# A change to a kernel

A Trainium2 kernel in raw Bass. Each change is traced through the code before it is run; then its result is given, and at the end why.

## The inputs

The reference program's inputs, by name, type and shape:

~~~text
L0_attn_x: float32 [32, 256, 128]
L0_attn_W_in: float32 [512, 128]
L0_attn_conv_w: float32 [256, 1, 4]
L0_attn_conv_b: float32 [256]
L0_attn_W_x: float32 [288, 256]
L0_attn_W_dt: float32 [256, 256]
L0_attn_b_dt: float32 [256]
L0_attn_A_log: float32 [256, 16]
L0_attn_D: float32 [256]
L0_attn_W_out: float32 [128, 256]
L0_ffn_w_gate: float32 [128, 8]
L0_ffn_w1: float32 [8, 128, 256]
L0_ffn_w3: float32 [8, 128, 256]
L0_ffn_w2: float32 [8, 256, 128]
~~~

## The kernel

This version passes the check below. Parts that the changes do not touch are left out, as marked.

~~~python
import concourse.bass as bass
from concourse import mybir
from contextlib import ExitStack
F32 = mybir.dt.float32
F32R = mybir.dt.float32r
I32 = mybir.dt.int32
U32 = mybir.dt.uint32
ALU = mybir.AluOpType
ACT = mybir.ActivationFunctionType
AX_X = mybir.AxisListType.X
P = 128
BATCH, SEQ, D = 32, 256, 128
TOKENS = BATCH * SEQ
TILES = TOKENS // P
GROUP = 512
GROUPS = TOKENS // GROUP
GT = GROUP // P
SPG = GROUP // SEQ
INNER, STATE, TAPS = 256, 16, 4
HALVES = INNER // P
# ... lines 21 to 24 left out
FULL = PAIRS // SLOTS - 1
MIXED = EXPERTS // 2
MOE_TILES = FULL + MIXED + 1
# ... lines 28 to 38 left out
STEPS_A = 12
EXP_CAP = 40.0
SLOT3 = 3
REGION = TOKENS + SLOTS
CHUNKS = ((0, 1), (1, 3))
# ... lines 44 to 49 left out
STORED = (STEPS_A - 2) // 2
SUMS = ((6, 7), (0, 1, 2, 3, 4, 5))
EARLY = (6, 7)
# ... lines 53 to 59 stand in the diff
    yt_dram = nc.dram_tensor("moe_out", (PAIRS, D), F32, kind="Internal").ap()
    ctx = ExitStack()
    with ctx:
        def sb(name, shape, dt=F32):
            return ctx.enter_context(nc.sbuf_tensor(name, shape, dt))
        def pb(name):
            return ctx.enter_context(nc.psum_tensor(name, [P, 2 * GROUP], F32))
        def sem(name):
            return ctx.enter_context(nc.semaphore(name))
        xacc = sb("xacc", [P, TILES, D])
        xnT = sb("xnT", [P, TOKENS])
        xn = sb("xn", [P, TILES * ROW])
# ... lines 72 to 78 stand in the diff
        bdt = sb("bdt", [P, HALVES])
        dsk = sb("dsk", [P, HALVES])
        dsk8 = sb("dsk8", [P, HALVES])
        wg = sb("wg", [P, EXPERTS])
        ident = sb("ident", [P, P])
# ... lines 84 to 86 left out
        dst_u = sb("dst_u", [P, MOE_TILES, GT], U32)
# ... lines 88 to 96 left out
        acc = sb("acc", [P, HALVES, GROUP])
        xc = sb("xc", [P, SLOT3, HALVES, GROUP])
        sz = sb("sz", [P, SLOT3, HALVES, GROUP])
        ebuf = sb("ebuf", [P, HALVES, GROUP])
        th = sb("th", [P, HALVES, GROUP])
        al = sb("al", [P, HALVES, GROUP])
        gbuf = sb("gbuf", [P, HALVES, GROUP])
# ... lines 104 to 110 stand in the diff
        wlox = sb("wlox", [P, 2 * HID], F32R)
        xhi = sb("xhi", [P, 2, SLOTS], F32R)
# ... lines 113 to 124 left out
        def flat(t):
            return t.rearrange("p a b -> p (a b)")
# ... lines 127 to 150 left out
        eid_f = flat(al[:, :, :])[:, 920:920 + ENTRIES]
        row_f = flat(al[:, :, :])[:, 960:960 + ENTRIES]
        pad_f = flat(al[:, :, :])[:, 1008:1016]
        st = flat(gbuf[:, :, :])[:, 0:QT * 6].rearrange("p (j s) -> p j s", s=6)
        mv = flat(gbuf[:, :, :])[:, 128:256].rearrange("p (q j s) -> p q j s", q=QUARTERS, s=2)
        var = flat(gbuf[:, :, :])[:, 256:320].rearrange("p (q j) -> p q j", q=QUARTERS)
        rst = flat(gbuf[:, :, :])[:, 320:384].rearrange("p (q j) -> p q j", q=QUARTERS)
        lnv = flat(gbuf[:, :, :])[:, 384:448].rearrange("p (q j) -> p q j", q=QUARTERS)
        nrt = flat(gbuf[:, :, :])[:, 448:448 + QT]
        rstd = sb("rstd", [P, QUARTERS, QT])
        shift = sb("shift", [P, QUARTERS, QT])
        def je(t):
# ... lines 163 to 169 stand in the diff
        inc = je(sz[:, 2, 1, :])
        m1 = gbuf[:, 1, 0:64]
# ... lines 172 to 175 left out
        cmp_m = flat(xc[:, 2, :, :])[:, 0:EXPERTS * STEPS_T].rearrange("p (e m) -> p e m", e=EXPERTS)
        cmp_t = flat(xc[:, 2, :, :])[:, 256:256 + ENTRIES * BINS].rearrange("p (t e) -> p t e", e=BINS)
        cmp_s = flat(y2[:, :, :])[:, 0:ENTRIES * BINS].rearrange("p (t e) -> p t e", e=BINS)
        tail = flat(xc[:, 2, :, :])[:, 896:896 + ENTRIES]
        at_t = flat(xc[:, 2, :, :])[:, 936:936 + ENTRIES]
        odd = flat(xc[:, 2, :, :])[:, 976:976 + ENTRIES]
        PA, PB, PC, PD = pb("PA"), pb("PB"), pb("PC"), pb("PD")
# ... lines 183 to 188 left out
        s_cst = sem("s_cst")
# ... lines 190 to 209 left out
        s_slot = sem("s_slot")
        s_eid = sem("s_eid")
        s_tab = sem("s_tab")
        s_scat = sem("s_scat")
        s_xr = sem("s_xr")
# ... lines 215 to 220 stand in the diff
        s_sz = sem("s_sz")
        s_u = sem("s_u")
        s_g = sem("s_g")
        s_abs = sem("s_abs")
        s_exp = sem("s_exp")
        s_ln = sem("s_ln")
# ... lines 227 to 233 stand in the diff
        s_add = sem("s_add")
        s_w13 = [sem(f"s_w13_{b}") for b in range(2)]
# ... lines 236 to 252 left out
        s_yc = sem("s_yc")
# ... lines 254 to 301 left out
        def _(sp):
# ... lines 303 to 316 left out
            sp.dma_start(cw[:, :, :], conv_w.rearrange("(c p) o k -> p c (o k)", p=P)).then_inc(s_wld, 16)
            sp.dma_start(cb[:, :], conv_b.rearrange("(c p) -> p c", p=P)).then_inc(s_wld, 16)
# ... lines 319 to 367 left out
            for e in range(EXPERTS):
                row = entry(pad_i, e, EXPERTS * REGION - SLOTS)
                sp.dma_start(xs_dram[bass.ds(row, SLOTS), :].rearrange("(j p) d -> p j d", p=P),
                             zrow[:, :, :].broadcast_to([P, GT, ROW])).then_inc(s_fill, 16)
# ... lines 372 to 378 left out
            sp.wait_ge(s_xp, 12)
# ... lines 380 to 406 left out
            held = {t + 2: load_up_last(t + 2, t % 2)}
# ... lines 408 to 412 left out
            for k in STORES:
                sp.wait_ge(s_got[k], 16 * TOP_K)
                sp.wait_ge(s_add, 2 * k + 3)
                at = slice(k * BLOCK, (k + 1) * BLOCK)
# ... lines 417 to 422 left out
            sp.wait_ge(s_store, 16 * (len(STORES) + len(last)))
        @block.gpsimd
# ... lines 425 to 430 stand in the diff
            gp.iota(iot[:, 0:STEPS_T], [[SUB, STEPS_T]], base=0, channel_multiplier=0).then_inc(s_cst, 1)
            gp.iota(iot[:, 128:128 + EXPERTS], [[-1, EXPERTS]], base=EXPERTS, channel_multiplier=0).then_inc(s_cst, 1)
            gp.iota(iot[:, 256:256 + FULL], [[2, FULL]], base=0, channel_multiplier=0).then_inc(s_cst, 1)
            gp.iota(iot[:, 256 + FULL:256 + ENTRIES], [[1, 2 * MIXED + 1]], base=0, channel_multiplier=0).then_inc(s_cst, 1)
            gp.iota(iot[:, 320:320 + EXPERTS], [[REGION, EXPERTS]], base=0, channel_multiplier=0).then_inc(s_cst, 1)
            gp.iota(iot[:, 136:136 + STORED * BLOCK], [[TOP_K * P * BLOCK, STORED], [P, BLOCK]], base=0,
                    channel_multiplier=1).then_inc(s_cst, 1)
# ... lines 438 to 444 stand in the diff
                             base=0, pattern=[[-1, P]], channel_multiplier=1).then_inc(s_cst, 1)
            gp.tensor_copy(thr, iot[:, 0:STEPS_T]).then_inc(s_con, 1)
# ... lines 447 to 462 left out
            for g in ROWS_P:
                normalise(g)
                if g == 6:
                    gp.wait_ge(s_wld, 16 * 10)
                    for k in range(TAPS):
                        gp.tensor_scalar(tap_raw[:, k, :], win_raw[:, 0, :], cw[:, 0, k:k + 1], None, ALU.mult).then_inc(s_tapw, 1)
            def follow(i):
                if 21 <= i < 32:
                    gp.wait_ge(s_dve, TABLES_AT - 2 + 2 * (i - 21))
                elif 32 <= i < 34:
                    gp.wait_ge(s_cv, 3)
                elif i == 34:
                    gp.wait_ge(s_cv, 4)
                elif i == 35:
                    gp.wait_ge(s_taps, 2)
                elif 36 <= i < 38:
                    gp.wait_ge(s_dt, 1)
                elif i == 38:
                    gp.wait_ge(s_cv, 5)
                elif i >= 39:
                    gp.wait_ge(s_ch, min(1 + (i - 39) * CHAIN // 9, (STEPS_A - 2) * CHAIN))
            for n, (q0, qn) in enumerate(CHUNKS):
                gp.wait_ge(s_slot, n + 1)
# ... lines 486 to 495 left out
            for t in range(MOE_TILES):
                gp.wait_ge(s_dst, t + 1)
                gp.wait_ge(s_yc, t + 1)
                for j in range(slots(t) // P):
                    if j == 1:
                        gp.wait_ge(s_h1, min(t + 3, MOE_TILES))
                    elif j == 2:
                        gp.wait_ge(s_h3, min(t + 3, MOE_TILES))
                    elif j == 3:
                        gp.wait_ge(s_T, min(t + 4, MOE_TILES))
                    gp.indirect_dma_start(yt_dram, bass.IndirectOffsetOnAxis(ap=dst_u[:, t, j:j + 1], axis=0),
                                          yo[t % OUTS][:, j, :], None, bounds_check=PAIRS - 1, oob_is_err=False).then_inc(s_ys[t % OUTS], 16)
            for b in range(OUTS):
                gp.wait_ge(s_ys[b], 16 * sum(slots(t) // P for t in range(b, MOE_TILES, OUTS)))
# ... lines 510 to 523 left out
        def _(pe):
            def setup(r):
# ... lines 526 to 533 left out
                elif r == 3:
                    pe.wait_ge(s_wcp, 2)
                    pe.wait_ge(s_tapw, TAPS)
                    for k in range(TAPS):
                        last = pe.transpose(PB[:, k * P:(k + 1) * P], tap_raw[:, k, :], ident[:, :])
                elif r == 1:
                    pe.wait_ge(s_wcp, 3)
                    for ib in range(2):
                        pe.transpose(PB[:, ib * P:(ib + 1) * P], wo_raw[:, ib * P:(ib + 1) * P], ident[:, :])
                    for n, rows in enumerate((wxB, wxC)):
                        for ib in range(2):
                            at = 512 + (n * 2 + ib) * P
                            last = pe.matmul(PB[:, at:at + P], rows[:, ib * P:(ib + 1) * P], inv16, start=True, stop=True)
                else:
                    pe.wait_ge(s_wcp, 5)
                    for ib in range(2):
                        for kb in range(2):
# ... lines 551 to 557 stand in the diff
                q = g * GT // QT
                if q >= 2:
                    pe.wait_ge(s_lcp, q - 1)
                for j in range(GT * g, GT * g + GT):
                    at = logits_at(q) + (j - q * QT) * EXPERTS
                    last = pe.matmul(PC[:, at:at + P], xnT[:, j * P:(j + 1) * P],
                                     wg[:, :].unsqueeze(1).broadcast_to([P, P // EXPERTS, EXPERTS]),
                                     start=True, stop=True)
                last.then_inc(s_lg, 1)
            def ranks(n):
                q0, qn = CHUNKS[n]
                pe.wait_ge(s_msk, choices(n))
                m = msk[:, q0 * QT:(q0 + qn) * QT, :].rearrange("p j e -> p (j e)")
                at, to = q0 * QT * EXPERTS, (q0 + qn) * QT * EXPERTS
                pe.matmul(PD[:, at:to], tri, m, start=True, stop=True).then_inc(s_rk, 1)
                pe.matmul(PD[:, 512 + at:512 + to], ones_pp, m, start=True, stop=True).then_inc(s_rk, 1)
# ... lines 574 to 587 stand in the diff
                if b:
                    pe.wait_ge(s_sz, g + 1)
                else:
                    pe.wait_ge(s_add, g - 1)
                for j in range(GT):
                    for k in range(HALVES):
                        last = pe.matmul(PB[:, j * D:(j + 1) * D], y2[:, k, j * P:(j + 1) * P], WoT[:, k, :],
                                         start=(k == 0), stop=(k == 1))
                last.then_inc(s_out, 1)
            def project(g, slot, b):
                static = isinstance(g, int)
                pe.wait_ge(s_xc, g + 1)
                if not (static and g < 1):
# ... lines 601 to 603 left out
                for c_ in range(HALVES):
                    for k in range(HALVES):
                        last = pe.matmul(PC[:, c_ * GROUP:(c_ + 1) * GROUP], Wc[:, k, c_ * P:(c_ + 1) * P],
                                         xc[:, slot, k, :], start=(k == 0), stop=(k == 1))
                last.then_inc(s_u, 1)
            def source(g, at=0, n=GROUP):
                return xnT[:, bass.ds(g * GROUP + (GROUP + at), n)] if not isinstance(g, int) else \
# ... lines 611 to 619 stand in the diff
                for c_ in range(HALVES):
                    last = pe.matmul(PB[:, c_ * GROUP:(c_ + 1) * GROUP],
                                     WinT[:, INNER + c_ * P:INNER + (c_ + 1) * P], source(g), start=True, stop=True)
                last.then_inc(s_z, 1)
            def mix(g, slot, a, b, c, d):
                static = isinstance(g, int)
# ... lines 626 to 636 stand in the diff
                    if not (static and g + 1 < 1):
                        pe.wait_ge(s_sz, g + 1)
                    if d:
# ... lines 640 to 647 stand in the diff
                    pe.wait_ge(s_xnp, ROWS_P.index(g) + 1)
                elif g in ROWS_V:
# ... lines 650 to 654 left out
                for j in range(GT):
                    t = g * GT + j
                    at = (g % 2) * 512 + j * P
                    last = pe.transpose(PA[:, at:at + P], xn_row[:, t, 0:D], ident[:, :])
# ... lines 659 to 686 left out
            def transp(t, n, b, first):
# ... lines 688 to 691 left out
                for j in range(slots(t) // P):
                    last = pe.transpose(PD[:, j * P:(j + 1) * P], xs[b][:, j, 0:D], ident[:, :])
                last.then_inc(s_T, 1)
            def up(t, b, first):
                pe.wait_ge(s_wlo, t + 1)
                pe.wait_ge(s_xhi, t + 1)
                for m, (ps, free, done) in enumerate(((PA, s_sil, s_h1), (PB, s_hid, s_h3))):
                    if not first:
# ... lines 700 to 705 stand in the diff
                    out_c = [ps[:, c_ * SLOTS:(c_ + 1) * SLOTS] for c_ in range(HALVES)]
                    w_c = [slice(m * HID + c_ * P, m * HID + (c_ + 1) * P) for c_ in range(HALVES)]
# ... lines 708 to 733 left out
            def down(t, n, b, first):
# ... lines 735 to 739 left out
                if not first:
                    pe.wait_ge(s_yc, t)
                for j in range(slots(t) // P):
                    for k in range(HALVES):
                        last = pe.matmul(PD[:, 512 + j * D:512 + (j + 1) * D],
                                         hid[b][:, k * SLOTS + j * P:k * SLOTS + (j + 1) * P],
# ... lines 746 to 752 stand in the diff
            up(1, 1, False)
# ... lines 754 to 762 left out
            for t in range(2 + (FULL - 4) // 2 * 2, MOE_TILES):
# ... lines 764 to 767 left out
                if t + 1 < MOE_TILES:
                    transp(t + 1, (t + 1) // 2, (t + 1) % 2, False)
                down(t - 1, (t - 1) // 2, (t - 1) % 2, False)
            pe.wait_ge(s_sil, MOE_TILES)
            convolved(STEPS_A)
            t = MOE_TILES - 1
            down(t, t // 2, t % 2, False)
# ... lines 775 to 783 stand in the diff
                pe.wait_ge(s_y2, GROUPS + h)
                for j in range(2 * h, 2 * h + 2):
                    at = h * GROUP + j * D
                    for k in range(HALVES):
                        last = pe.matmul(PB[:, at:at + D], y2[:, k, j * P:(j + 1) * P], WoT[:, k, :],
# ... lines 789 to 791 left out
        def _(act):
            act.preload_act_table_set("natural_log_exp_and_others")
            def setup(r):
                act.wait_ge(s_wtp, (0, 3, 1, 2).index(r) + 1)
                if r == 0:
                    act.activation(WinT[:, :], PB[:, 0:512], ACT.Copy).then_inc(s_wcp, 1)
                    act.activation(wdtT, PB[:, 512:1024].rearrange("p (a b) -> p a b", a=2), ACT.Copy).then_inc(s_wcp, 1)
                elif r == 3:
                    act.activation(Wtap[:, :, :], PB[:, 0:512].rearrange("p (a b) -> p a b", a=TAPS),
                                   ACT.Copy).then_inc(s_wcp, 1)
# ... lines 802 to 808 stand in the diff
                                   ACT.Copy).then_inc(s_wcp, 1)
                    act.activation(dsk8[:, :], dsk[:, :], ACT.Copy, scale=-8.0).then_inc(s_wcp, 1)
                    act.activation(nbdt[:, :], bdt[:, :], ACT.Copy, scale=-1.0).then_inc(s_wcp, 1)
                    act.activation(bdt05[:, :], bdt[:, :], ACT.Copy, scale=0.05).then_inc(s_wcp, 1)
            def softmax_exp(n):
                q0, qn = CHUNKS[n]
                J = slice(q0 * QT, (q0 + qn) * QT)
                act.wait_ge(s_dlt, choices(n))
                act.activation(den[:, J], dlt[:, J], ACT.Exp).then_inc(s_edl, 1)
            def normalise(g):
                q = g * GT // QT
                act.wait_ge(s_shift, q + 1)
                for t in range(g * GT, (g + 1) * GT):
                    at = slice(t - q * QT, t - q * QT + 1)
                    last = act.activation(xn_row[:, t, 0:D], xacc[:, t, :], ACT.Identity,
                                          bias=shift[:, q, at], scale=rstd[:, q, at])
                last.then_inc(s_xna, 1)
            def root(q):
# ... lines 827 to 829 left out
                act.activation(rst[:, q], lnv[:, q], ACT.Exp, scale=-0.5).then_inc(s_std, 1)
            def take(g):
                act.wait_ge(s_xt, g + 1)
                act.activation(xnT[:, g * GROUP:(g + 1) * GROUP], PA[:, (g % 2) * 512:(g % 2) * 512 + 512],
                               ACT.Copy).then_inc(s_xnT, 1)
# ... lines 835 to 862 left out
            normalise(15)
# ... lines 864 to 881 stand in the diff
                static = isinstance(g, int)
                nxt = (slot + 1) % SLOT3
                def conv():
                    act.wait_ge(s_xr, g + 2)
# ... lines 886 to 898 stand in the diff
                        act.wait_ge(s_ch, g * CHAIN - 2 * CHAIN + 1)
                    for c_ in range(HALVES):
                        last = act.activation(th[:, c_, :], ebuf[:, c_, :], ACT.Tanh, scale=0.05,
                                              bias=bdt05[:, c_:c_ + 1])
                    last.then_inc(s_th, 1)
                    act.wait_ge(s_th, g)
                    if not (static and g < 2):
                        act.wait_ge(s_ch, g * CHAIN - 2 * CHAIN + 5)
                    act.activation(al[:, :, :], th[:, :, :], ACT.Copy, bias=0.5, scale=0.5).then_inc(s_al, 1)
                if c and static and g == STEPS_A:
# ... lines 909 to 913 left out
                if b:
                    act.preload_act_table_set("natural_log_exp_and_others")
                    act.wait_ge(s_u, g + 1)
                    if not (static and g < 1):
                        act.wait_ge(s_th, g)
                    for c_ in range(HALVES):
                        last = act.activation(ebuf[:, c_, :], PC[:, c_ * GROUP:(c_ + 1) * GROUP], ACT.Abs,
                                              bias=bdt[:, c_:c_ + 1])
                    last.then_inc(s_abs, 1)
                    act.wait_ge(s_abs, g + 1)
                    act.activation(ebuf[:, :, :], ebuf[:, :, :], ACT.Exp, scale=-1.0).then_inc(s_exp, 1)
                    act.wait_ge(s_exp, g + 1)
                    act.activation(ebuf[:, :, :], ebuf[:, :, :], ACT.Ln, bias=1.0).then_inc(s_ln, 1)
                    act.preload_act_table_set("silu_and_others")
# ... lines 928 to 941 stand in the diff
            def round_w(t, n, b, first):
# ... lines 943 to 945 left out
                act.activation(whi[:, b, :], w13[b], ACT.Copy).then_inc(s_whi, 1)
            def round_mixed(t, b):
# ... lines 948 to 951 left out
                act.activation(whix[:, :], w13x[m], ACT.Copy).then_inc(s_whix, 1)
# ... lines 953 to 963 left out
            def round_x(t, b):
                act.wait_ge(s_T, t + 1)
                act.activation(xhi[:, b, 0:slots(t)], PD[:, 0:slots(t)], ACT.Copy).then_inc(s_xhi, 1)
            def gate(t, first):
# ... lines 968 to 970 left out
                act.activation(halves(sil, t), halves(PA[:, :], t), ACT.Silu).then_inc(s_sil, 1)
            def tile_step(t, n, b, more):
# ... lines 973 to 975 left out
                if more and isinstance(t, int) and is_mixed(t + 1):
# ... lines 977 to 979 left out
            held = STEPS_A - 1
            mix(held, held % SLOT3, True, True, True, True, True)
            round_w(0, 0, 0, True)
            round_x(0, 0)
            act.wait_ge(s_z, held + 2)
# ... lines 985 to 992 stand in the diff
            gate(1, False)
# ... lines 994 to 1010 left out
        def _(ve):
            count = [0]
            def link(ins):
                count[0] += 1
                ins.then_inc(s_dve, 1)
                ve.wait_ge(s_dve, count[0])
            ve.sem_inc(s_add, 1)
            def spread(q, j0, j1):
                if j0 == 0:
                    ve.wait_ge(s_x[q] if q else s_x0, 16)
                for j in range(j0, j1):
                    if q == 0 and j == QT // 2:
                        ve.wait_ge(s_x[q], 16)
                    last = ve.bn_stats(st[:, j, :], xacc[:, q * QT + j, :])
                link(last)
            def variance(q):
# ... lines 1027 to 1029 left out
                ve.tensor_scalar(var[:, q], mv[:, q, :, 1], EPS, None, ALU.add).then_inc(s_var, 1)
                ve.wait_ge(s_var, q + 1)
            def factors(q):
# ... lines 1033 to 1036 left out
                ve.scalar_tensor_tensor(shift[:, q], mv[:, q, :, 0], -1.0, rstd[:, q],
                                        ALU.mult, ALU.mult).then_inc(s_shift, 1)
            def scale(g):
# ... lines 1040 to 1053 left out
            def take_logits(q):
                ve.wait_ge(s_lg, (q + 1) * QT // GT)
                at, Q = logits_at(q), slice(q * QT, (q + 1) * QT)
                ve.tensor_copy(L[:, Q, :], je(PC[:, at:at + QT * EXPERTS])).then_inc(s_lcp, 1)
# ... lines 1058 to 1060 left out
            def choose(n):
# ... lines 1062 to 1068 left out
                ve.tensor_tensor(msk[:, J, :], oh1[:, J, :], oh2[:, J, :], ALU.add).then_inc(s_msk, 1)
                ve.tensor_tensor(dlt[:, J], m2[:, J], m1[:, J], ALU.subtract).then_inc(s_dlt, 1)
            def place(n):
# ... lines 1072 to 1080 left out
                link(ve.tensor_tensor(tmp[:, J, :], tmp[:, J, :], je(PD[:, 0:512])[:, J, :], ALU.add))
                link(ve.tensor_tensor(tmp[:, J, :], tmp[:, J, :], reg0.unsqueeze(1).broadcast_to(shape), ALU.add))
                for k, oh in enumerate((oh1, oh2)):
                    link(ve.tensor_tensor(L2[:, J, :], oh[:, J, :], tmp[:, J, :], ALU.mult))
                    link(ve.reduce_sum(sf[:, k, J], L2[:, J, :], AX_X))
                ve.wait_ge(s_edl, n + 1)
                link(ve.tensor_scalar(c1[:, J], den[:, J], 1.0, None, ALU.add))
                link(ve.reciprocal(xn_row[:, J, SHARE], c1[:, J]))
                link(ve.tensor_tensor(xn_row[:, J, SHARE + 1], xn_row[:, J, SHARE], den[:, J], ALU.mult))
# ... lines 1090 to 1096 stand in the diff
                    ve.wait_ge(s_ch, g * CHAIN - CHAIN + n)
                if part == 0:
                    ve.wait_ge(s_th, g)
                    step(ve.scalar_tensor_tensor(gbuf[:, :, :], th[:, :, :], -1.0, xc[:, prv], ALU.add, ALU.mult))
                    ve.wait_ge(s_al, g)
                    step(ve.tensor_scalar(al[:, :, :], al[:, :, :], 0.01, 0.99, ALU.max, ALU.min))
# ... lines 1103 to 1109 stand in the diff
                    after(4)
                    for c_ in range(HALVES):
                        last = ve.tensor_tensor_scan(hbuf[:, c_, :], al[:, c_, :], gbuf[:, c_, :], 0.0, ALU.mult, ALU.add)
                    step(last)
                elif part == 3:
                    after(5)
                    step(ve.scalar_tensor_tensor(hbuf[:, :, :], gates[:, 1:2, :].broadcast_to([P, HALVES, GROUP]), 1.0,
                                                 hbuf[:, :, :], ALU.add, ALU.mult))
                else:
                    after(6)
                    for c_ in range(HALVES):
# ... lines 1121 to 1125 left out
                    if part == 4:
                        ve.tensor_tensor(y2[:, :, :], hbuf[:, :, :], sz[:, prv], ALU.mult).then_inc(s_y2, 1)
                    else:
                        for h in range(2):
                            at = slice(h * SEQ, (h + 1) * SEQ)
                            ve.tensor_tensor(y2[:, :, at], hbuf[:, :, at], sz[:, prv, :, at], ALU.mult).then_inc(s_y2, 1)
            def softplus(g):
                ve.wait_ge(s_ln, g + 1)
                for c_ in range(HALVES):
# ... lines 1135 to 1153 stand in the diff
                if static and (g - 2) // 2 in EARLY:
                    ve.wait_ge(s_got[(g - 2) // 2], 16 * TOP_K)
                at = bass.ds(g * GT - 2 * GT, GT) if not static else slice((g - 2) * GT, (g - 1) * GT)
                ve.tensor_tensor(xacc[:, at, :], PB[:, 0:GROUP].rearrange("p (j d) -> p j d", j=GT),
# ... lines 1158 to 1192 stand in the diff
            factors(0)
            spread(1, 0, QT)
            variance(1)
            spread(2, 0, H)
            factors(1)
            spread(2, H, QT)
            variance(2)
            spread(3, 0, QT)
# ... lines 1201 to 1252 left out
            ve.tensor_scalar(tile_r[:, :], eid_f, -1.0, float(EXPERTS), ALU.mult, ALU.add).then_inc(s_tab, 1)
            mixer(ve, mix, 0, 1)
            ve.wait_ge(s_tab, 1)
            ve.wait_ge(s_slot, len(CHUNKS))
# ... lines 1257 to 1259 left out
            def low(t, b, first):
# ... lines 1261 to 1263 left out
                ve.tensor_tensor(xlo[:, b, 0:slots(t)], PD[:, 0:slots(t)], xhi[:, b, 0:slots(t)].bitcast(F32), ALU.subtract).then_inc(s_xlo, 1)
            def glu(t, b, first):
# ... lines 1266 to 1269 left out
                ve.tensor_tensor(halves(hid[b], t), halves(sil, t), halves(PB[:, :], t), ALU.mult).then_inc(s_hid, 1)
# ... lines 1271 to 1301 left out
            def share(t, b, first):
# ... lines 1303 to 1306 left out
                ve.tensor_tensor(part[:, 0:n, :], mine[:, 0:n, :], xs[b][:, 0:n, SHARE:SHARE + TOP_K],
                                 ALU.mult).then_inc(s_part, 1)
                ve.scalar_tensor_tensor(dst_u[:, tile_at(t), 0:n], mine[:, 0:n, 1].unsqueeze(1), float(P * BLOCK),
                                        xs[b][:, 0:n, HOME].unsqueeze(1), ALU.mult, ALU.add).then_inc(s_dst, 1)
            def sum_p(t, b, first):
                ve.wait_ge(s_part, t + 1)
                if not first:
                    ve.wait_ge(s_yc, t - 1)
                n = slots(t) // P
                ve.reduce_sum(slot_p[:, b, 0:n], part[:, 0:n, :], AX_X).then_inc(s_ps, 1)
            def scale_y(t, b, ring, used):
# ... lines 1318 to 1322 left out
                ve.tensor_tensor(yo[ring][:, 0:n, :], PD[:, 512:512 + n * D].rearrange("p (j d) -> p j d", j=n),
                                 slot_p[:, b, 0:n].unsqueeze(2).broadcast_to([P, n, D]), ALU.mult).then_inc(s_yc, 1)
# ... lines 1325 to 1345 left out
            held = STEPS_A - 1
# ... lines 1347 to 1354 left out
            turns = (MOE_TILES - 1 - opening) // OUTS
# ... lines 1356 to 1362 left out
            for t in range(opening + turns * OUTS, MOE_TILES):
                static_step_v(t)
# ... lines 1365 to 1400 stand in the diff
            for part_ in range(3):
                chain(g, slot, part_)
# ... lines 1403 to 1408 stand in the diff
            for part_ in range(3):
                chain(g, slot, part_)
# ... lines 1411 to 1413 left out
            for h in range(2):
                ve.wait_ge(s_out, GROUPS + 1 + h)
                ve.wait_ge(s_got[BLOCKS - 1], 16 * TOP_K)
                at = slice(TILES - GT + 2 * h, TILES - GT + 2 * h + 2)
                ve.tensor_tensor(xacc[:, at, :], PB[:, h * (GROUP + 2 * D):h * (GROUP + 2 * D) + 2 * D].rearrange("p (j d) -> p j d", j=2),
                                 xacc[:, at, :], ALU.add).then_inc(s_add, 1)
# ... lines 1420 to 1440 left out
~~~

## The check

Each version is built for the chip and then run in the instruction-level simulator with its race detector on. The run must end, and the outputs must be finite and agree with the reference within bounds. A version can fail by a data race, a semaphore race, a deadlock, NaN or inf, wrong values, a read of memory that it has not written, or a refusal by the build. The simulator fills memory that was never written with NaN and refuses most reads of bytes that still belong to an earlier tile.

## Change 1, to the kernel above

~~~diff
--- before.py
+++ after.py
@@ -53,7 +53,10 @@
 STORES = (5, 6)
 OUTS = 8
 CHAIN = 7
+B_USED, C_USED = 4, 6
 TABLES_AT = 78
+STRIP = 32
+STRIPS = P // STRIP
 def block_kernel(nc, x, W_in, conv_w, conv_b, W_x, W_dt, b_dt, A_log, D_skip, W_out,
                  w_gate, w1, w3, w2, out):
     xs_dram = nc.dram_tensor("moe_in", (EXPERTS * REGION, ROW), F32, kind="Internal").ap()
@@ -72,7 +75,7 @@
         xn_row = xn[:, :].rearrange("p (t r) -> p t r", r=ROW)
         WinT = sb("WinT", [P, 2 * INNER])
         Wc = sb("Wc", [P, HALVES, INNER])
-        WgB = sb("WgB", [P, 4, P])
+        WgS = sb("WgS", [P, HALVES, STRIP])
         WoT = sb("WoT", [P, HALVES, D])
         cw = sb("cw", [P, HALVES, TAPS])
         cb = sb("cb", [P, HALVES])
@@ -104,7 +107,9 @@
         hbuf = sb("hbuf", [P, HALVES, GROUP])
         Wtap = sb("Wtap", [P, TAPS, P])
         y2 = sb("y2", [P, HALVES, GROUP])
-        thg = sb("thg", [P, SLOT3, 2, GROUP])
+        held_g = sb("held_g", [P, 2, GROUP])
+        lgt = sb("lgt", [P, P])
+        tg = sb("tg", [P, STRIPS, 2])
         whi = sb("whi", [P, 2, 2 * HID], F32R)
         wlo = sb("wlo", [P, 2, 2 * HID], F32R)
         whix = sb("whix", [P, 2 * HID], F32R)
@@ -163,7 +168,7 @@
             return t.rearrange("p (j e) -> p j e", e=EXPERTS)
         L = je(hbuf[:, 0, :])
         L2 = je(hbuf[:, 1, :])
-        oh1, oh2 = je(thg[:, 2, 0, :]), je(thg[:, 2, 1, :])
+        oh1, oh2 = je(held_g[:, 0, :]), je(held_g[:, 1, :])
         msk = je(y2[:, 0, :])
         tmp = je(y2[:, 1, :])
         tot = je(sz[:, 2, 0, :])
@@ -215,6 +220,7 @@
         s_xp = sem("s_xp")
         s_z = sem("s_z")
         s_tap0 = sem("s_tap0")
+        s_c0 = sem("s_c0")
         s_taps = sem("s_taps")
         s_cv = sem("s_cv")
         s_xc = sem("s_xc")
@@ -227,7 +233,10 @@
         s_dt = sem("s_dt")
         s_th = sem("s_th")
         s_al = sem("s_al")
-        s_thg = sem("s_thg")
+        s_lt = sem("s_lt")
+        s_tg = sem("s_tg")
+        s_gb = sem("s_gb")
+        s_hold = sem("s_hold")
         s_ch = sem("s_ch")
         s_y2 = sem("s_y2")
         s_out = sem("s_out")
@@ -425,6 +434,7 @@
         def _(gp):
             gp.memset(ident[:, :], 0.0).then_inc(s_cst, 1)
             gp.memset(tri, 0.0).then_inc(s_cst, 1)
+            gp.memset(WgS[:, :, :], 0.0).then_inc(s_cst, 1)
             gp.memset(ones_pp, 1.0).then_inc(s_cst, 1)
             gp.memset(inv16, 1.0 / STATE).then_inc(s_cst, 1)
             gp.memset(ones64, 1.0).then_inc(s_cst, 1)
@@ -438,7 +448,7 @@
             gp.iota(iot[:, 136 + STORED * BLOCK:136 + TILES], [[TOP_K * P * BLOCK, BLOCKS - STORED], [1, BLOCK]],
                     base=STORED * TOP_K * P * BLOCK, channel_multiplier=BLOCK).then_inc(s_cst, 1)
             gp.iota(iot[:, 200:201], [[0, 1]], base=PAIRS, channel_multiplier=1).then_inc(s_cst, 1)
-            gp.wait_ge(s_cst, 13)
+            gp.wait_ge(s_cst, 14)
             gp.affine_select(out=ident[:, :], in_=ident[:, :], compare_op=ALU.not_equal, fill=1.0,
                              base=0, pattern=[[-1, P]], channel_multiplier=1).then_inc(s_cst, 1)
             gp.affine_select(out=tri, in_=tri, compare_op=ALU.is_ge, fill=1.0,
@@ -551,7 +561,7 @@
                             last = pe.matmul(PB[:, ib * 256:(ib + 1) * 256], wx_raw[:, kb, ib * P:(ib + 1) * P],
                                              wdtT[:, kb, :], start=(kb == 0), stop=(kb == 1))
                 last.then_inc(s_wtp, 1)
-            pe.wait_ge(s_cst, 15)
+            pe.wait_ge(s_cst, 16)
             pe.wait_ge(s_wg, 16)
             def logits(g):
                 pe.wait_ge(s_xnT, g + 1)
@@ -574,14 +584,25 @@
             def gates(g, slot, b):
                 static = isinstance(g, int)
                 if not (static and g < 1):
-                    pe.wait_ge(s_thg, g)
+                    pe.wait_ge(s_ch, g * CHAIN - CHAIN + B_USED)
+                    if static and g == STEPS_A - 1:
+                        pe.wait_ge(s_hold, 1)
                 else:
                     pe.wait_ge(s_slot, len(CHUNKS))
+                for k in range(HALVES):
+                    for j in range(STRIPS):
+                        last = pe.matmul(PD[j * STRIP:(j + 1) * STRIP, 0:P], WgS[:, k, :],
+                                         xc[:, slot, k, j * P:(j + 1) * P], start=(k == 0), stop=(k == 1))
+                last.then_inc(s_g, 1)
+            def spread(g):
+                pe.wait_ge(s_tg, g)
+                if not (isinstance(g, int) and g < 2):
+                    pe.wait_ge(s_ch, g * CHAIN - 2 * CHAIN + C_USED)
                 for n in range(2):
-                    for k in range(HALVES):
-                        last = pe.matmul(PD[:, n * GROUP:(n + 1) * GROUP], WgB[:, n * 2 + k, :],
-                                         xc[:, slot, k, :], start=(k == 0), stop=(k == 1))
-                last.then_inc(s_g, 1)
+                    rows_n = PD[:, n * GROUP:(n + 1) * GROUP].rearrange("p (j b c) -> p b j c", j=STRIPS, b=STRIPS)
+                    for b in range(STRIPS):
+                        last = pe.transpose(rows_n[:, b], tg[:, b, n:n + 1].broadcast_to([P, P]), ident[:, :])
+                last.then_inc(s_gb, 1)
             def out(g, slot, b):
                 static = isinstance(g, int)
                 pe.wait_ge(s_y2, g - 1)
@@ -611,9 +632,10 @@
                     xnT[:, (g + 1) * GROUP + at:(g + 1) * GROUP + at + n]
             def convolved(g):
                 pe.matmul(PA[:, GROUP:2 * GROUP], WinT[:, P:2 * P], source(g), start=True, stop=True).then_inc(s_xr, 1)
-                pe.matmul(PA[:, SEQ:GROUP], WinT[:, 0:P], source(g, SEQ, SEQ), start=True, stop=True)
+                both = PA[:, 0:GROUP].rearrange("p (s l) -> p s l", s=SPG)
+                src = source(g).rearrange("p (s l) -> p s l", s=SPG)
                 for j in range(TAPS):
-                    last = pe.matmul(PA[:, j:SEQ], Wtap[:, TAPS - 1 - j, :], source(g, 0, SEQ - j),
+                    last = pe.matmul(both[:, :, j:SEQ], Wtap[:, TAPS - 1 - j, :], src[:, :, 0:SEQ - j],
                                      start=(j == 0), stop=(j == TAPS - 1))
                 last.then_inc(s_xp, 1)
             def gated(g):
@@ -626,11 +648,15 @@
                 if a and not (static and g == STEPS_A):
                     if not (static and g + 1 < 1):
                         pe.wait_ge(s_taps, g + 1)
-                    if static and g == 0:
-                        pe.wait_ge(s_xc, 1)
+                    pe.wait_ge(s_c0, g + 1)
                     convolved(g)
+                if c and not (static and g == STEPS_A):
+                    spread(g)
                 if d:
                     out(g, slot, b)
+                if c and static and g == STEPS_A:
+                    pe.wait_ge(s_yc, MOE_TILES)
+                    spread(g)
                 if b:
                     project(g, slot, b)
                 if a:
@@ -640,8 +666,6 @@
                         pe.wait_ge(s_add, g)
                     gated(g)
                 if b:
-                    if static and g == STEPS_A:
-                        pe.wait_ge(s_yc, MOE_TILES)
                     gates(g, slot, b)
             def rows(g, between=None):
                 if g in ROWS_P:
@@ -700,6 +724,7 @@
                         pe.wait_ge(free, t)
                     elif m == 0:
                         pe.wait_ge(s_taps, STEPS_A + 1)
+                        pe.wait_ge(s_c0, STEPS_A + 1)
                     else:
                         pe.wait_ge(s_sz, STEPS_A + 1)
                         pe.wait_ge(s_add, STEPS_A - 1)
@@ -746,7 +771,8 @@
                                          (w2x[t - FULL] if mixed and j >= GT // 2 else w2b[b])[:, k * D:(k + 1) * D],
                                          start=(k == 0), stop=(k == 1))
                 last.then_inc(s_y, 1)
-            pe.wait_ge(s_thg, STEPS_A)
+            pe.wait_ge(s_lt, STEPS_A)
+            pe.wait_ge(s_hold, 1)
             transp(0, 0, 0, True)
             up(0, 0, True)
             transp(1, 0, 1, False)
@@ -775,9 +801,11 @@
             pe.wait_ge(s_hid, MOE_TILES)
             mixer(pe, mix, STEPS_A, GROUPS - 1)
             g = GROUPS - 1
+            spread(g)
             project(g, g % SLOT3, True)
             out(g, g % SLOT3, True)
             gates(g, g % SLOT3, True)
+            spread(g + 1)
             out(g + 1, (g + 1) % SLOT3, False)
             pe.wait_ge(s_add, GROUPS)
             for h in range(2):
@@ -802,7 +830,7 @@
                 elif r == 1:
                     act.activation(WoT[:, :, :], PB[:, 0:256].rearrange("p (a b) -> p a b", a=2), ACT.Copy,
                                    scale=-0.125).then_inc(s_wcp, 1)
-                    act.activation(WgB[:, :, :], PB[:, 512:1024].rearrange("p (a b) -> p a b", a=4),
+                    act.activation(WgS[:, :, 0:2], PB[:, 512:1024].rearrange("p (n k b) -> p k n b", n=2, k=HALVES)[:, :, :, 0],
                                    ACT.Copy).then_inc(s_wcp, 1)
                 else:
                     act.activation(Wc[:, :, :], PB[:, 0:512].rearrange("p (a b) -> p a b", a=2),
@@ -864,18 +892,16 @@
             take(14)
             take(15)
             act.wait_ge(s_xr, 1)
-            act.activation(acc[:, 1, :], PA[:, GROUP:2 * GROUP], ACT.Identity, bias=cb[:, 1:2], scale=cw[:, 1, TAPS - 1:TAPS])
-            act.wait_ge(s_xp, 1)
-            act.activation(acc[:, 0, SEQ:GROUP], PA[:, SEQ:GROUP], ACT.Identity,
-                           bias=cb[:, 0:1], scale=cw[:, 0, TAPS - 1:TAPS]).then_inc(s_tap0, 1)
+            act.activation(acc[:, 1, :], PA[:, GROUP:2 * GROUP], ACT.Identity, bias=cb[:, 1:2],
+                           scale=cw[:, 1, TAPS - 1:TAPS]).then_inc(s_tap0, 1)
             setup(1)
             softmax_exp(1)
             act.preload_act_table_set("silu_and_others")
             setup(2)
+            act.wait_ge(s_xp, 1)
+            act.activation(xc[:, 0, 0, :], PA[:, 0:GROUP], ACT.Silu, bias=cb[:, 0:1]).then_inc(s_c0, 1)
             act.wait_ge(s_taps, 1)
-            act.activation(xc[:, 0, 0, 0:SEQ], PA[:, 0:SEQ], ACT.Silu, bias=cb[:, 0:1])
-            act.activation(xc[:, 0].rearrange("p a b -> p (a b)")[:, SEQ:2 * GROUP], flat(acc[:, :, :])[:, SEQ:2 * GROUP],
-                           ACT.Silu).then_inc(s_xc, 1)
+            act.activation(xc[:, 0, 1, :], acc[:, 1, :], ACT.Silu).then_inc(s_xc, 1)
             act.wait_ge(s_z, 1)
             act.activation(sz[:, 0].rearrange("p a b -> p (a b)"), PB[:, :], ACT.Silu).then_inc(s_sz, 1)
             def mix(g, slot, a, b, c, d, held=False):
@@ -886,13 +912,11 @@
                     if not (static and g + 1 < 1):
                         act.wait_ge(s_xc, g + 1)
                     act.activation(acc[:, 1, :], PA[:, GROUP:2 * GROUP], ACT.Identity,
-                                   bias=cb[:, 1:2], scale=cw[:, 1, TAPS - 1:TAPS])
+                                   bias=cb[:, 1:2], scale=cw[:, 1, TAPS - 1:TAPS]).then_inc(s_tap0, 1)
                     act.wait_ge(s_xp, g + 2)
                     if not (static and g < 2):
                         act.wait_ge(s_ch, g * CHAIN - CHAIN)
-                    act.activation(xc[:, nxt, 0, 0:SEQ], PA[:, 0:SEQ], ACT.Silu, bias=cb[:, 0:1])
-                    act.activation(acc[:, 0, SEQ:GROUP], PA[:, SEQ:GROUP], ACT.Identity,
-                                   bias=cb[:, 0:1], scale=cw[:, 0, TAPS - 1:TAPS]).then_inc(s_tap0, 1)
+                    act.activation(xc[:, nxt, 0, :], PA[:, 0:GROUP], ACT.Silu, bias=cb[:, 0:1]).then_inc(s_c0, 1)
                 def decay():
                     act.wait_ge(s_dt, g)
                     if not (static and g < 2):
@@ -928,14 +952,18 @@
                 if a and not held:
                     act.wait_ge(s_z, g + 2)
                     act.activation(sz[:, nxt].rearrange("p a b -> p (a b)"), PB[:, :], ACT.Silu).then_inc(s_sz, 1)
-                if b:
-                    act.wait_ge(s_g, g + 1)
-                    act.activation(thg[:, slot].rearrange("p a b -> p (a b)"), PD[:, :], ACT.Tanh,
-                                   scale=0.5).then_inc(s_thg, 1)
                 if a and not held:
                     act.wait_ge(s_taps, g + 2)
-                    act.activation(xc[:, nxt].rearrange("p a b -> p (a b)")[:, SEQ:2 * GROUP], flat(acc[:, :, :])[:, SEQ:2 * GROUP],
-                                   ACT.Silu).then_inc(s_xc, 1)
+                    act.activation(xc[:, nxt, 1, :], acc[:, 1, :], ACT.Silu).then_inc(s_xc, 1)
+                if b:
+                    if held:
+                        act.wait_ge(s_gb, g)
+                        act.activation(held_g[:, :, :], PD[:, :].rearrange("p (n l) -> p n l", n=2), ACT.Copy).then_inc(s_hold, 1)
+                    act.wait_ge(s_lt, g + 1)
+                    if not (static and g < 1):
+                        act.wait_ge(s_gb, g)
+                    act.activation(tg[:, :, :], lgt[:, :].rearrange("p (b n) -> p b n", b=STRIPS)[:, :, 0:2], ACT.Tanh,
+                                   scale=0.5).then_inc(s_tg, 1)
             mixer(act, mix, 0, 1)
             act.wait_ge(s_tab, 1)
             mixer(act, mix, 1, STEPS_A - 1)
@@ -985,8 +1013,7 @@
             act.activation(sz[:, STEPS_A % SLOT3].rearrange("p a b -> p (a b)"), PB[:, :], ACT.Silu).then_inc(s_sz, 1)
             round_w(1, 0, 1, True)
             act.wait_ge(s_taps, held + 2)
-            act.activation(xc[:, STEPS_A % SLOT3].rearrange("p a b -> p (a b)")[:, SEQ:2 * GROUP], flat(acc[:, :, :])[:, SEQ:2 * GROUP],
-                           ACT.Silu).then_inc(s_xc, 1)
+            act.activation(xc[:, STEPS_A % SLOT3, 1, :], acc[:, 1, :], ACT.Silu).then_inc(s_xc, 1)
             gate(0, True)
             round_x(1, 1)
             round_w(2, 1, 0, False)
@@ -1090,7 +1117,8 @@
                 ve.tensor_copy(slot_u[:, :, J], sf[:, :, J]).then_inc(s_slot, 1)
             def chain(g, slot, part):
                 prv = (slot + 2) % SLOT3
-                gates = thg[:, prv]
+                kept = isinstance(g, int) and g == STEPS_A - 1
+                gates = held_g if kept else PD[:, :].rearrange("p (n l) -> p n l", n=2)
                 def step(ins):
                     ins.then_inc(s_ch, 1)
                 def after(n):
@@ -1103,7 +1131,10 @@
                 elif part == 1:
                     after(2)
                     step(ve.memset(al[:, :, :].rearrange("p a (s l) -> p a s l", s=SPG)[:, :, :, 0], 0.0))
-                    ve.wait_ge(s_thg, g)
+                    if kept:
+                        ve.wait_ge(s_hold, 1)
+                    else:
+                        ve.wait_ge(s_gb, g)
                     step(ve.scalar_tensor_tensor(gbuf[:, :, :], gates[:, 0:1, :].broadcast_to([P, HALVES, GROUP]), 1.0,
                                                  gbuf[:, :, :], ALU.add, ALU.mult))
                 elif part == 2:
@@ -1135,19 +1166,20 @@
                     last = ve.scalar_tensor_tensor(ebuf[:, c_, :], PC[:, c_ * GROUP:(c_ + 1) * GROUP],
                                                    nbdt[:, c_:c_ + 1], ebuf[:, c_, :], ALU.max, ALU.add)
                 last.then_inc(s_dt, 1)
-            def tap(g, j, c_):
-                if c_ == 0:
-                    if j == 1:
-                        ve.wait_ge(s_tap0, g + 2)
-                    else:
-                        ve.wait_ge(s_cv, g * 2 + j + 1)
-                own = slice(1 - c_, SPG)
-                a_v = acc[:, c_, :].rearrange("p (s l) -> p s l", s=SPG)[:, own, j:SEQ]
-                p_v = PA[:, c_ * GROUP:(c_ + 1) * GROUP].rearrange("p (s l) -> p s l", s=SPG)[:, own]
-                ins = ve.scalar_tensor_tensor(a_v, p_v[:, :, 0:SEQ - j], cw[:, c_, TAPS - 1 - j:TAPS - j],
-                                              a_v, ALU.mult, ALU.add)
-                if c_ == HALVES - 1:
-                    ins.then_inc(s_taps if j == TAPS - 1 else s_cv, 1)
+            def turn(g):
+                ve.wait_ge(s_g, g + 1)
+                if not (isinstance(g, int) and g < 1):
+                    ve.wait_ge(s_tg, g)
+                ve.transpose(lgt[:, :], PD[:, 0:P]).then_inc(s_lt, 1)
+            def tap(g, j):
+                if j == 1:
+                    ve.wait_ge(s_tap0, g + 2)
+                else:
+                    ve.wait_ge(s_cv, g * 2 + j + 1)
+                a_v = acc[:, 1, :].rearrange("p (s l) -> p s l", s=SPG)[:, :, j:SEQ]
+                p_v = PA[:, GROUP:2 * GROUP].rearrange("p (s l) -> p s l", s=SPG)
+                ve.scalar_tensor_tensor(a_v, p_v[:, :, 0:SEQ - j], cw[:, 1, TAPS - 1 - j:TAPS - j],
+                                        a_v, ALU.mult, ALU.add).then_inc(s_taps if j == TAPS - 1 else s_cv, 1)
             def add_out(g):
                 static = isinstance(g, int)
                 ve.wait_ge(s_out, g)
@@ -1158,35 +1190,34 @@
                                  xacc[:, at, :], ALU.add).then_inc(s_add, 1)
             def mix(g, slot, a, b, c, d):
                 if a:
-                    tap(g, 1, 0)
-                    tap(g, 1, 1)
+                    tap(g, 1)
                 if d:
                     add_out(g)
                 if c:
                     chain(g, slot, 0)
                 if a:
-                    tap(g, 2, 0)
-                    tap(g, 2, 1)
+                    tap(g, 2)
                 if c:
                     chain(g, slot, 1)
                 if a:
-                    tap(g, 3, 0)
-                    tap(g, 3, 1)
+                    tap(g, 3)
                 if c:
                     chain(g, slot, 2)
                     chain(g, slot, 3)
+                if b:
+                    turn(g)
+                if c:
                     chain(g, slot, 4)
                 if b:
                     softplus(g)
             def mix_before_experts(g, slot, a, b, c, d):
-                tap(g, 1, 0)
-                tap(g, 1, 1)
+                tap(g, 1)
                 add_out(g)
                 chain(g, slot, 0)
                 for j in (2, 3):
-                    tap(g, j, 0)
-                    tap(g, j, 1)
+                    tap(g, j)
                 softplus(g)
+                turn(g)
             H = QT // 2
             spread(0, 0, QT)
             variance(0)
@@ -1365,36 +1396,32 @@
             g = STEPS_A
             slot = g % SLOT3
             chain(g, slot, 0)
-            tap(g, 1, 0)
-            tap(g, 1, 1)
+            tap(g, 1)
             t = MOE_TILES - 1
             scale_y(t, t % 2, t % OUTS, t // OUTS)
             add_out(g)
-            tap(g, 2, 0)
-            tap(g, 2, 1)
+            tap(g, 2)
             chain(g, slot, 1)
-            tap(g, 3, 0)
-            tap(g, 3, 1)
+            tap(g, 3)
             chain(g, slot, 2)
             chain(g, slot, 3)
+            turn(g)
             chain(g, slot, 4)
             softplus(g)
             for g in range(STEPS_A + 1, GROUPS - 2):
                 mix(g, g % SLOT3, True, True, True, True)
             g = GROUPS - 2
             slot = g % SLOT3
-            tap(g, 1, 0)
-            tap(g, 1, 1)
+            tap(g, 1)
             add_out(g)
             chain(g, slot, 0)
-            tap(g, 2, 0)
-            tap(g, 2, 1)
+            tap(g, 2)
             chain(g, slot, 1)
-            tap(g, 3, 0)
-            tap(g, 3, 1)
+            tap(g, 3)
             chain(g, slot, 2)
             softplus(g)
             chain(g, slot, 3)
+            turn(g)
             chain(g, slot, 4)
             g = GROUPS - 1
             slot = g % SLOT3
@@ -1403,6 +1430,7 @@
             softplus(g)
             chain(g, slot, 3)
             add_out(g)
+            turn(g)
             chain(g, slot, 4)
             g = GROUPS
             slot = g % SLOT3
~~~

### Trace

1. Hunks in the diff's order.
 - Constants: `B_USED, C_USED = 4, 6`, `STRIP = 32`, `STRIPS = 4`.
 - SBUF: `WgB` becomes `WgS` [P, 2, 32]; `thg` becomes `held_g`, `lgt` and `tg`; `oh1`/`oh2` move to `held_g`.
 - Semaphores: `s_c0`, `s_lt`, `s_tg`, `s_gb` and `s_hold` replace `s_thg`.
 - Pool: one more memset (`WgS`); the counts go from 13 to 14 and from 15 to 16.
 - PE `gates`: four strips into PD[32j.., 0:128]; new `spread` transposes `tg` into both PD banks.
 - PE `convolved`: both sequences of half 0 into PA bank 0. `mix`: waits `s_c0`, calls `spread`. `up`, the expert entry and the tail follow.
 - ACT: `WgS` copy, half-0 Silu from PA, `tg` Tanh, `held_g` copy.
 - DVE: `chain` reads PD or `held_g`; new `turn`; `tap` on half 1 only; `mix`, `mix_before_experts` and the tails call `turn`.

2. Space. `WgB` (2048 bytes) and `thg` (12288) go; `WgS` (256), `held_g` (4096), `lgt` (512) and `tg` (32) come. SBUF use shrinks, so the space question closes.

3. Constants setup. The new memset increments `s_cst` before the wait, and 13 becomes 14. Two selects follow, so PE's 16 equals the old 15 plus one. `WgS[:, :, 0:2]` is read as (k, n) from PB's (n, k, b), column b = 0, which matches the layout `at = 512 + (n * 2 + ib) * P`. Columns 2 to 31 come from the memset. ACT's copy follows `s_wtp`, reached through PE work that uses Pool's constants. Every column that `gates` loads therefore has a writer.

4. Do the strips, the turn and the spread put each token in its place? The matmul leaves PD[32j+n, t] as logit n of token 128j+t. The 32×32 block transpose gives lgt[32j+c, 32b+n] as logit n of token 128j+32b+c. Tanh reads columns 0:2 of each block into tg[32j+c, b, n]. The PE transpose of the broadcast column gives every partition tg[i, b, n] at i = 32j+c, and `rows_n[:, b]` is (j, c) at 128j+32b+c. The values land correctly.

5. Legality. DVE's transpose works in 32×32 blocks, by the Trainium skill's vector page, and that is what `turn` needs; it is fp32 from PSUM into SBUF. The strip outputs start at partitions 0, 32, 64 and 96, which are column tiles. Each strip's `start=(k == 0)` clears only its own quadrant of the bank, by the skill's PSUM page, so interleaving four groups is sound. The fp32 transposes overwrite and accumulate nothing. `chain` takes one PSUM input (`gates`) and one SBUF input per instruction. Whether the builder takes a [P, 4, 32] output with a 128-wide operand is not shown; the element counts agree.

6. `convolved`. j = 0 writes all 512 columns with start; j = 1, 2, 3 write columns j:256 of each sequence. One group fills the bank. The next write of PA bank 0 waits `s_c0 >= g + 1`, which the Silu of group g gives (group 0 gives 1, mix(g) gives g+2). PA bank 1 is covered by `s_taps`, since the taps follow `s_tap0`. At g = 0 both waits are for 1. This closes.

7. Half-0 Silu no longer waits for `s_taps`. For g = 1 it writes xc[:, 2, 0, :], which holds `cmp_m` and part of `cmp_t`. ACT passes `act.wait_ge(s_tab, 1)` between mixer 0 and mixer 1, and DVE increments `s_tab` at `tile_r`, after the tables feeding `eid_f`. For g ≥ 2 it waits `s_ch >= g*7 - 7`, so chain(g-1), the last DVE reader of slot g-2, is over. The uses of the other aliases of `xc` lie in omitted lines.

8. Chain counting. Part 0 makes two steps, part 1 makes steps 3 (memset) and 4 (the B gate), part 2 makes step 5, part 3 step 6 (the C gate), part 4 step 7. Chains begin at g = 1, so chain(g) step n is `s_ch` = 7(g-1)+n. `B_USED = 4` and `C_USED = 6` name the right steps.

9. A middle trip, g = 5.
 - PE: `spread(5)` waits `s_tg >= 5` and `s_ch >= 31`, the C read of chain(4). It gives `s_gb` 5.
 - DVE: chain(5) part 1 waits `s_gb >= 5` and reaches `s_ch` 32.
 - PE: `gates(5)` waits `s_ch >= 5*7-7+4 = 32` and overwrites bank 0 while DVE may read C in bank 1.
 - DVE: `turn(5)` follows chain parts 1, 2 and 3 in `mix` and waits `s_g >= 6`.
 - ACT: tg(5) waits `s_lt >= 6` and `s_gb >= 5`.

 No cycle. The first trip, `gates(0)`, waits `s_slot >= 2`; DVE must have passed `place` for both chunks before `turn(0)`. Those calls are in omitted lines.

10. The last step before the experts, g = STEPS_A - 1 = 11. `gates(11)` is static or dynamic alike subject to `pe.wait_ge(s_ch, g * CHAIN - CHAIN + B_USED)`, here 77 - 7 + 4 = 74. If static it also waits `s_hold >= 1`; the second wait is added to the first and does not replace it. Who brings `s_ch` to 74? Only chain(11) steps 3 and 4, which are part 1, on DVE.

11. DVE's order at this step is `mix_before_experts`: `tap(g, 1)`, `add_out(g)`, `chain(g, slot, 0)`, taps 2 and 3, `softplus(g)`, `turn(g)`. Only part 0 runs. Chains 1 to 10 give 70, part 0 gives 72. Then `turn(11)` stops at `ve.wait_ge(s_g, g + 1)`, that is 12. `s_g` rises once per `gates` call, so 12 needs `gates(11)`, which waits for 74.

12. Could parts 1 onward of chain(11) come before `turn(11)`? The call of `mix_before_experts` is in an omitted line, but its name, its body without parts 1 to 4, and `kept = isinstance(g, int) and g == STEPS_A - 1` all mark it as the step whose chain finishes among the expert tiles. `held_g` exists so that this late chain can read gates after PD goes to the experts. DVE issues in order and its wait blocks what follows, so parts 1 onward sit behind `turn(11)`.

13. Could another engine break the loop? ACT's hold needs `s_gb >= 11`, which `spread(11)` gives: its waits are `s_tg >= 11` and `s_ch >= 69`, both met. So `s_hold` becomes 1. ACT then waits `s_lt >= 12`, which `turn(11)` must give. PE is at `s_ch >= 74`, DVE at `s_g >= 12`, and no other instruction increments `s_ch`. The cycle stays closed.

14. The remaining places. At g = 12 DVE runs chain parts 0 to 3 before `turn(g)`. At g = 14 and 15 part 1 precedes `turn` too. PE's tail calls `spread(15)`, `gates(15)`, `spread(16)` in that order, with counts 15 and 16 matching `s_tg`. These hold but come after the stop.

15. Weighing. Layout, banks and counts hold through group 10. At group 11 PE's `gates(11)` needs `s_ch` 74 while DVE, at 72, waits in `turn(11)` for `gates(11)`. This happens on every schedule and precedes any expert compute. The forecast is a deadlock; the remaining doubt is the omitted call line of `mix_before_experts`.

Verdict before the run: it deadlocks (chance of passing: 4 in 100).

### Result

The version deadlocked.

~~~text
DeadlockException: Deadlock detected!
simulate(): machine quiescent with 5 timeline(s) still parked — deadlock:
  Core 0: DVE waits for PE, PE waits for DVE.
  The program has branches, so an instruction said to be still to come may never run.
  Core 0: DVE is stuck at I-4684 (EventSemaphore, just before kernel.py:1173): s_g (Sem144) is 11 and must be >= 12. PE I-2524 (Matmult, kernel.py:594) would add 1, but comes 8 instructions after I-2516, where PE is stuck; 4 more instructions would add to it.
  Core 0: PE is stuck at I-2516 (EventSemaphore, just before kernel.py:594): s_ch (Sem155) is 72 and must be >= 74. DVE I-4698 (Memset, kernel.py:1133) would add 1, but comes 8 instructions after I-4684, where DVE is stuck; 39 more instructions would add to it.
  Core 0: ACT is stuck at I-3589 (EventSemaphore, just before kernel.py:965): s_lt (Sem151) is 11 and must be >= 12. DVE I-4685 (StreamTranspose, kernel.py:1173) would add 1, but comes 1 instruction after I-4684, where DVE is stuck; 4 more instructions would add to it.
  Core 0: SP is stuck at I-264 (EventSemaphore, just before kernel.py:338): s_whi (Sem181) is 0 and must be >= 1. ACT I-3592 (Activation, kernel.py:974) would add 1, but comes 2 instructions after I-3589, where ACT is stuck; 19 more instructions would add to it.
  Core 0: PL is stuck at I-1348 (EventSemaphore, just before kernel.py:516): s_dst (Sem197) is 0 and must be >= 1. DVE I-4690 (TensorScalarPtr, kernel.py:1340) would add 1, but comes 4 instructions after I-4684, where DVE is stuck; 27 more instructions would add to it.
~~~

## Trying a fix

Steps 10 to 13 found this. PE I-2516 needs `s_ch` 74 and sees 72; DVE I-4684 needs `s_g` 12 and sees 11. At group 11 the `s_hold` wait in `gates` must replace the `B_USED` wait, because `held_g` serves the late chain.

~~~diff
--- before.py
+++ after.py
@@ -585,7 +585,8 @@
                 static = isinstance(g, int)
                 if not (static and g < 1):
-                    pe.wait_ge(s_ch, g * CHAIN - CHAIN + B_USED)
                     if static and g == STEPS_A - 1:
                         pe.wait_ge(s_hold, 1)
+                    else:
+                        pe.wait_ge(s_ch, g * CHAIN - CHAIN + B_USED)
                 else:
                     pe.wait_ge(s_slot, len(CHUNKS))
~~~

ACT copies PD into `held_g` after `s_gb` 11 and before its `s_lt` wait, so `s_hold` arrives without `turn(11)`. `gates(11)` then overwrites only copied data and brings `s_g` to 12. `chain(11)` reads `held_g`, and `spread(12)` still waits for `s_ch` 76, so no count changes. The risk is a second fault in the expert phase or the tail, which has not run yet and rests partly on left-out lines. Chance of passing: 82 in 100.

The patched version passed the check.

The run confirms that the loop at group 11 is gone and that the expert phase and the tail, which the forecast held as a risk, pass the check; the patched version was not run on a chip. The patch cures the fault. `s_hold` orders `gates(11)` behind ACT's copy out of PD, and the other groups after group 0 keep their `B_USED` wait. It gives up no part of the change, and the printed code shows no other place to mend.

## Why change 1 failed

The deciding rule comes from the code and the message: an engine issues in order, so an increment never comes if it stands behind a wait that cannot be met without it, even by way of another engine. Before the change, `gates` waited `s_thg`, which rose on ACT's Tanh out of PD. DVE then read `thg`, so the reuse of PD by `gates(g)` did not wait for any step of `chain(g)`.

A chip would hang too (not run), since the Trainium skill's hang page names an unsatisfiable set of semaphore waits as a usual cause.

The trace in hindsight. The forecast was right, and by the true cause. Steps 10 and 11 decided it.

Step 9 is false at "`s_ch >= 31`, the C read of chain(4)". The code gives 35 - 14 + 6 = 27, and step 6 of chain(4) is 21 + 6 = 27. Its 32 for `gates(5)` is right, and the conclusion of no cycle there stands.

Step 12 rested on the left-out call of `mix_before_experts`. The message settles it, placing the Memset of `chain` part 1 behind DVE's stuck wait in `turn`. Step 13's claim that ACT passes the hold is also borne out, since ACT is stuck on `s_lt`. Step 7 left other aliases open; the failing run stopped too early to judge them all, but the patched version passed.

To carry over. When a buffer-reuse wait counts steps of another engine's chain, check at every step of the loop, and first at one whose chain is split, where the counted part stands: if it stands behind a wait on the very result being gated, the count can never be met. Where that step reads a saved copy instead, the completion of the copy is what the reuse must wait for.
